# A change to a kernel

A Trainium2 kernel in raw Bass. Each change is traced through the code before it is run; then its result is given, and at the end why.

## The inputs

From the reference program:

~~~python
kernel_name = 'mk_adaln_d1_jaxref_r8_71baa8'
_drawn_inputs = setup_inputs
def setup_inputs(seed: int=0):
    np.random.seed(seed)
    _w = jnp.asarray
    def _L0_attn_setup():
        import jax, jax.numpy as jnp
        import numpy as np
        HIDDEN = 256
        KEY = 256
        EPS = 1e-05
        key = jax.random.key(seed)
        k1, k2, k3 = jax.random.split(key, 3)
        B, S = (4, 256)
        x = jax.random.normal(k1, (B, S, HIDDEN), dtype=jnp.float32)
        bq = 1.0 / np.sqrt(HIDDEN)
        qkv = jax.random.uniform(k2, (HIDDEN, KEY * 3), minval=-bq, maxval=bq, dtype=jnp.float32)
        bo = 1.0 / np.sqrt(KEY)
        o_proj = jax.random.uniform(k3, (KEY, HIDDEN), minval=-bo, maxval=bo, dtype=jnp.float32)
        gamma = jnp.ones((HIDDEN,), dtype=jnp.float32)
        beta = jnp.zeros((HIDDEN,), dtype=jnp.float32)
        return {'x': x, 'qkv': qkv, 'o_proj': o_proj, 'gamma': gamma, 'beta': beta}
    _L0_attn_in = _L0_attn_setup()
    def _L0_ffn_setup():
        import jax, jax.numpy as jnp
        import numpy as np
        TOP_K = 4
        key = jax.random.key(seed)
        ks = jax.random.split(key, 8)
        B, S, D, E, H, HS = (2, 256, 256, 16, 128, 512)
        scaled = lambda k, shape, fan: jax.random.normal(k, shape, jnp.float32) * fan ** (-0.5)
        return {'x': jax.random.normal(ks[0], (B, S, D), jnp.float32), 'w_router': scaled(ks[1], (D, E), D), 'we1': scaled(ks[2], (E, D, H), D), 'we3': scaled(ks[3], (E, D, H), D), 'we2': scaled(ks[4], (E, H, D), H), 'ws1': scaled(ks[5], (D, HS), D), 'ws3': scaled(ks[6], (D, HS), D), 'ws2': scaled(ks[7], (HS, D), HS)}
    _L0_ffn_in = _L0_ffn_setup()
    _L0_c = _w((lambda *s: np.random.randn(*s).astype(np.float32) * 0.05)(2, 256))
    _L0_wmod = _w((lambda *s: np.random.randn(*s).astype(np.float32) * 0.05)(256, 6 * 256) * 256 ** (-0.5))
    _d = {'L0_attn_x': _L0_attn_in['x'], 'L0_attn_qkv': _L0_attn_in['qkv'], 'L0_attn_o_proj': _L0_attn_in['o_proj'], 'L0_attn_gamma': _L0_attn_in['gamma'], 'L0_attn_beta': _L0_attn_in['beta'], 'L0_ffn_w_router': _L0_ffn_in['w_router'], 'L0_ffn_we1': _L0_ffn_in['we1'], 'L0_ffn_we3': _L0_ffn_in['we3'], 'L0_ffn_we2': _L0_ffn_in['we2'], 'L0_ffn_ws1': _L0_ffn_in['ws1'], 'L0_ffn_ws3': _L0_ffn_in['ws3'], 'L0_ffn_ws2': _L0_ffn_in['ws2'], 'L0_c': _L0_c, 'L0_wmod': _L0_wmod}
    _x0 = _d['L0_attn_x']
    _d['L0_attn_x'] = jax.random.normal(jax.random.fold_in(jax.random.key(seed), 1), (2, 1024, 256), dtype=_x0.dtype)
    del _x0
    return _d
def setup_inputs(seed=0):
    import zlib
    import numpy as np
    out = dict(_drawn_inputs(seed))
    spreads = {'L0_attn_gamma': (1.0, 0.6), 'L0_attn_beta': (0.0, 0.8)}
    factors = {'L0_attn_qkv': 5.127,
     'L0_attn_o_proj': 5.288,
     'L0_ffn_w_router': 3.585,
     'L0_ffn_we1': 3.366,
     'L0_ffn_we3': 3.273,
     'L0_ffn_we2': 3.227,
     'L0_ffn_ws1': 7.321,
     'L0_ffn_ws3': 6.899,
     'L0_ffn_ws2': 6.845}
    for name, (base, spread) in spreads.items():
        noise = np.random.default_rng([zlib.crc32(name.encode()), seed]).standard_normal(out[name].shape)
        drawn = base * np.exp(spread * noise) if base else spread * noise
        out[name] = jnp.asarray(drawn.astype(out[name].dtype))
    for name, factor in factors.items():
        out[name] = (out[name] * factor).astype(out[name].dtype)
    return out
~~~

## The kernel

This version passes the check below. Parts that the changes do not touch are left out, as marked.

~~~python
from contextlib import ExitStack
import concourse.bass as bass
from concourse import mybir
F32 = mybir.dt.float32
F32R = mybir.dt.float32r
I32 = mybir.dt.int32
U32 = mybir.dt.uint32
ALU = mybir.AluOpType
ACT = mybir.ActivationFunctionType
AX = mybir.AxisListType
PE_ENGINE, SP_ENGINE, DVE_ENGINE = mybir.EngineType.PE, mybir.EngineType.SP, mybir.EngineType.DVE
P = 128
D = 256
DC = D // P
B, S = 2, 1024
T = B * S
NT = S // P
TILES = B * NT
E = 16
TOPK = 4
# ... lines 21 to 24 left out
TB = 512
NB = T // TB
BT = TB // P
# ... lines 28 to 39 left out
ORDER = (0, 1, 2, 3, 4, 5, 8, 6, 9, 7, 10, 11, 12, 13, 14, 15)
AT = tuple(ORDER.index(tile) for tile in range(TILES))
# ... lines 42 to 51 left out
NTL = (T * TOPK - E) // P + E + 1
NPAIR = NTL // 2
UNITS_SH = NB * SH
RING = 4
# ... lines 56 to 60 left out
def loads_of(n):
    return sum(len(tiles_of(m)) for m in range(n % RING, n + 1, RING))
# ... lines 63 to 65 left out
RINGED = NPAIR - OWN
def own_loads():
    return sum(len(tiles_of(n)) for n in range(RINGED, NPAIR))
OWN_BEHIND = {5 + 3 * m: RINGED + m for m in range(OWN)}
# ... lines 70 to 75 stand in the diff
    return tile if tile < NT + BT else tile - NT - BT
UNITS_OF = [index // BT + 1 for index in (index_of(t) for t in range(TILES))]
UNITS = sum(UNITS_OF)
def units_of(t):
    first, i = sum(UNITS_OF[:t]), index_of(t)
# ... lines 81 to 84 left out
def token_runs():
# ... lines 86 to 90 left out
        else:
            runs.append([t, token, 1])
# ... lines 93 to 99 stand in the diff
def norms_of(s):
    if s < 0:
# ... lines 102 to 115 left out
def adaln_block(nc, x, qkv, o_proj, gamma, beta, w_router, we1, we3, we2, ws1, ws3, ws2, c_in, wmod, out):
# ... lines 117 to 119 left out
    with ctx:
        def sem(name):
            return ctx.enter_context(nc.semaphore(name))
        ORIGIN = (nc.sbuf_base + 31) // 32 * 32
        A, Bq, C, X1, HR = 0, 15360, 32768, 40960, 45056
        MISC = 49664
        free = [MISC]
        def at(name, where, shape, dt=F32):
            return nc.alloc_sbuf_tensor_at(name, list(shape), dt, offset=ORIGIN + 4 * where)
        def sb(name, shape, dt=F32):
            n = 1
            for m in shape[1:]:
                n *= m
            where = free[0]
            free[0] += (n + 7) // 8 * 8
            return at(name, where, shape, dt)
# ... lines 136 to 142 left out
        wmod_sb = at("wmod_sb", A + 2048, [P, DC, 6 * D])
# ... lines 144 to 147 left out
        xf = at("xf", A + 8704, [P, 2, DC, P])
        probs = at("probs", A + 9216, [P, 2, S])
# ... lines 150 to 156 stand in the diff
        w_hi_r = at("w_hi_routed", Bq + 3072, [P, E, WX], F32R)
        act_g = at("act_g", Bq + 15360, [P, 2, TB])
# ... lines 159 to 180 left out
        x1 = at("x1", X1, [P, TILES, D])
        hrow = at("hrow", HR, [P, TILES, ROW])
        hrow_i = hrow[:].bitcast(I32)
        empty = at("empty", HR + (TILES - 1) * ROW, [P, ROW])
        xs = at("xs", HR, [P, RING, 2, ROW])
        xs_own = [at(f"xs_own{n}", where, [P, ROW]) for n, where in enumerate(
# ... lines 187 to 192 stand in the diff
        gate_b = sb("gate_b", [P, B, D])
        ident = sb("ident", [P, P])
        ident_r = sb("ident_r", [P, P], F32R)
# ... lines 196 to 204 stand in the diff
        aside = at("aside", free[0] + 8 * E, [P, 2, NTL])
# ... lines 206 to 212 stand in the diff
        table_out = sb("table_out", [P, 1])
# ... lines 214 to 222 left out
        region = sb("region", [P, E])
# ... lines 224 to 230 stand in the diff
        above = sb("above", [P, BT, E])
# ... lines 232 to 235 left out
        in_group = sb("in_group", [P, E, 1])
# ... lines 237 to 239 left out
        over = at("over", free[0], [P, E, E])
# ... lines 241 to 273 left out
        ps = ctx.enter_context(nc.psum_tensor("ps", [P, 8, BANK], F32))
        X0, Y0, Y1, TR = 4, 6, 7, 6
# ... lines 276 to 281 left out
        LG_AT, RANK_AT, COUNT_AT = D, D + 4 * E, D + 8 * E
        def pv_side(t, at_, n):
            bank = Y1 if t == TILES - 1 else 2 * (t % 2) + 1
            return ps[:, bank, at_:at_ + n]
        s_ld_c, s_ld_cols, s_ld_qkv, s_ld_o, s_ld_wr = (sem(n) for n in (
            "ld_c", "ld_cols", "ld_qkv", "ld_o", "ld_wr"))
        s_ld_wmod = [sem(f"ld_wmod{n}") for n in range(3)]
# ... lines 289 to 296 stand in the diff
            "mod1", "gate_a_raw", "gate_a", "mod_cols", "gate_b_raw"))
        s_gb = sem("gate_b")
        s_table, s_eps = sem("act_table"), sem("eps")
        s_constr, s_wqk_mm, s_wvo_mm, s_wvo_raw, s_wvf = (sem(n) for n in (
            "const_r", "wqk_mm", "wvo_mm", "wvo_raw", "wvo_gated"))
        s_wqk, s_wvo_hi, s_wvo_lo = (sem(n) for n in ("wqk", "wvo_hi", "wvo_lo"))
        tl = {n: sem("t_" + n) for n in (
# ... lines 304 to 308 left out
        s_veps, s_rstd = sem("variance_eps"), sem("inverse_std")
        s_q, s_qhi, s_qlo = (sem(n) for n in ("query_mm", "query_hi", "query_lo"))
# ... lines 311 to 315 left out
        s_rt, s_shifted, s_rexp, s_lg_mm, s_rank_read = (sem(n) for n in (
            "router_chain", "shifted", "router_exp", "last_logits_mm", "rank_read"))
        s_chosen, s_carry, s_rank_mm, s_slots, s_tv, s_places_mm, s_places = (sem(n) for n in (
            "chosen", "carry", "rank_mm", "slots", "tile_values", "places_mm", "places"))
        s_empty, s_regions, s_ones2 = sem("empty_row"), sem("empty_regions"), sem("router_const")
        s_sent = sem("rows_sent")
        s_whi_s, s_wlo_s, s_whi_r, s_wlo_r = (sem(n) for n in (
            "w_hi_shared", "w_lo_shared", "w_hi_routed", "w_lo_routed"))
        s_ab, s_y, s_silu, s_g, s_gated, s_shared = (sem(n) for n in (
            "gate_up_mm", "down_mm", "silu", "g", "shared_gated", "shared_added"))
        s_xs = [sem(f"xs_loaded{n}") for n in range(RING)]
        s_own, s_kept = sem("own_places_loaded"), sem("ends_kept")
        s_back = [sem(f"y_sent{n}") for n in range(RING)]
        s_rxT, s_rxhi, s_rxlo, s_rgu, s_rsilu, s_rg, s_rgT, s_rghi, s_rglo, s_rdown, s_ry = (sem("r_" + n) for n in (
            "xT", "xhi", "xlo", "gate_up", "silu", "g", "gT", "ghi", "glo", "down", "y"))
        s_yin = [[sem(f"y_in{k}_{b}") for b in range(NB)] for k in (1, 2, 3)]
        s_mark_const, s_marks = sem("mark_const"), sem("marks")
        s_sum, s_scaled, s_done = sem("sums"), sem("rows_scaled"), sem("tiles_done")
        x_t = x.rearrange("b (i p) d -> b i p d", p=P)
        out_t = out.rearrange("b (i p) d -> (b i) p d", p=P)
        def load_routed(eng, first, end, sem_):
            for c in range(DC):
                rows = slice(c * P, (c + 1) * P)
                for w, to in ((we1, w1_at(c)), (we3, w3_at(c))):
                    eng.dma_start(w_raw_r[:, first:end, to:to + H],
                                  w[first:end, rows, :].rearrange("e p h -> p e h")).then_inc(sem_, 16)
            eng.dma_start(w_raw_r[:, first:end, W2:WX], we2[first:end].rearrange("e p d -> p e d")).then_inc(sem_, 16)
        def rows_of(n):
            if n < RINGED:
                return [xs[:, n % RING, i, :] for i in tiles_of(n)]
            return [xs_own[2 * (n - RINGED) + i][:] for i in tiles_of(n)]
        def rows_loaded(eng, n):
            if n < RINGED:
# ... lines 349 to 370 stand in the diff
            def empty_regions(first):
                regions = xg[0:E * CAP, :].rearrange("(e r) w -> r e w", r=CAP)
                sp.dma_start(regions[0:P, first:first + E // 4],
                             empty[:].rearrange("p (e w) -> p e w", e=1).broadcast_to((P, E // 4, ROW))
# ... lines 375 to 383 left out
            sp.wait_ge(s_gb_mm, B)
            sp.wait_ge(s_wvo_mm, 1)
            for c in range(DC):
                rows = slice(c * P, (c + 1) * P)
                sp.dma_start(w_raw_s[:, :, w1_at(c):w1_at(c) + H],
                             ws1[rows, :].rearrange("p (e h) -> p e h", h=H)).then_inc(s_ld_s, 16)
                sp.dma_start(w_raw_s[:, :, w3_at(c):w3_at(c) + H],
                             ws3[rows, :].rearrange("p (e h) -> p e h", h=H)).then_inc(s_ld_s, 16)
# ... lines 392 to 400 left out
            for n, (first, end) in enumerate(LOADS):
# ... lines 402 to 407 left out
                load_routed(sp, first, end, s_ld_w[n])
            sp.wait_ge(s_places, 3)
# ... lines 410 to 416 stand in the diff
                    row = sp.snap(of[i], min_val=0, max_val=XG_ROWS - P)
                    sp.dma_start(rows_of(n)[i], xg[bass.ds(row, P), :]).then_inc(loaded, 16)
            for n in range(RINGED):
                if n % 8 == 0:
                    sp.load(place, places[0:1, 2 * n:2 * n + 16])
                if n == 0:
                    sp.wait_ge(s_sent, 16 * TILES * TOPK)
                if n >= RING:
                    sp.wait_ge(s_rxlo, n - RING + 1)
                load_rows(n, place[2 * (n % 8):2 * (n % 8) + 2], s_xs[n % RING])
                if n in OWN_BEHIND:
                    m = OWN_BEHIND[n]
                    sp.load(own_place, places[0:1, 2 * m:2 * m + 2])
                    if m == RINGED:
                        sp.wait_ge(s_y, UNITS_FIRST)
# ... lines 432 to 440 stand in the diff
            for b in range(NB - 1):
                sp.wait_ge(s_done, b + 1)
                for t in range(b * BT, (b + 1) * BT):
# ... lines 444 to 454 stand in the diff
            nc.gpsimd.memset(ident[:], 1.0).then_inc(s_const, 1)
            nc.gpsimd.memset(mask_raw[:], 0.0).then_inc(s_const, 1)
            nc.gpsimd.memset(minus_half[:], -0.5).then_inc(s_const, 1)
            pool.wait_ge(s_const, 3)
            pool.wait_ge(s_eps, 1)
            nc.gpsimd.affine_select(out=ident[:], in_=ident[:], compare_op=ALU.is_equal, fill=0.0, base=0,
                                    pattern=[[-1, P]], channel_multiplier=1).then_inc(s_const, 1)
            nc.gpsimd.affine_select(out=mask_raw[:], in_=mask_raw[:], compare_op=ALU.is_ge, fill=MASKED,
                                    base=0, pattern=[[-1, P]], channel_multiplier=1).then_inc(s_const, 1)
            nc.gpsimd.memset(empty[:], 0.0).then_inc(s_empty, 1)
            def router_constants():
                nc.gpsimd.memset(ones[:], 1.0).then_inc(s_ones2, 1)
                nc.gpsimd.memset(earlier[:], 1.0).then_inc(s_ones2, 1)
                nc.gpsimd.memset(carry[:], 0.0).then_inc(s_ones2, 1)
# ... lines 469 to 548 left out
            for r in range(RING):
                nc.gpsimd.memset(sent_all[:, :, r:r + 1], 16.0 * loads_of(NPAIR - RING + r)).then_inc(s_mark_const, 1)
            send(TILES * TOPK - sent[0])
# ... lines 552 to 561 stand in the diff
                act.dma_start(wmod_sb[:, :, 2 * n * D:2 * (n + 1) * D],
                              wmod[:, 2 * n * D:2 * (n + 1) * D].rearrange("(c p) n -> p c n", p=P)
                              ).then_inc(s_ld_wmod[n], 16)
            tables = [0]
            def load_table(func):
                act.wait_ge(s_eps, 1)
                if tables[0]:
                    act.wait_ge(s_table, tables[0])
                nc.scalar.activation(table_out[:], eps[:], func).then_inc(s_table, 1)
# ... lines 571 to 578 stand in the diff
            act.wait_ge(s_const, 5)
            nc.scalar.activation(ident_r[:], ident[:], ACT.Copy).then_inc(s_constr, 1)
            nc.scalar.activation(mask_r[:], mask_raw[:], ACT.Copy).then_inc(s_constr, 1)
            act.wait_ge(s_wt_mm, 1)
            nc.scalar.activation(wT_sb[:, 0, :, :], ps[:, 6, :].rearrange("p (k c) -> p k c", k=DC), ACT.Copy
                                 ).then_inc(s_wt_a, 1)
# ... lines 585 to 590 stand in the diff
            def wvo_copy():
                act.wait_ge(s_wvo_mm, 1)
                nc.scalar.activation(wT_sb[:, 2, :, :], ps[:, 7, :].rearrange("p (c d) -> p c d", c=DC), ACT.Copy
                                     ).then_inc(s_wvo_raw, 1)
            def wvo_split(b):
                act.wait_ge(s_wvf, b + 1)
                nc.scalar.activation(wvo_hi[:, b, :, :], wT_sb[:, b, :, :], ACT.Copy).then_inc(s_wvo_hi, 1)
            def gate_a_copy():
                act.wait_ge(s_ga_mm, 2)
                nc.scalar.activation(mod_a[:, 1, 2 * D:3 * D], ps[:, 3, 0:D], ACT.Copy).then_inc(s_ga_raw, 1)
# ... lines 601 to 604 left out
            def split_shared(e):
                act.wait_ge(s_ld_s, 5 * 16)
                act.wait_ge(s_wvo_lo, B)
                nc.scalar.activation(w_hi_s[:, e, 0:W2], w_raw_s[:, e, 0:W2], ACT.Copy).then_inc(s_whi_s, 1)
            def split_routed(e):
                act.wait_ge(s_ld_w[LOAD_OF[e]], 5 * 16)
                done(act, "pv", TILES - 1)
                nc.scalar.activation(w_hi_r[:, e, :], w_raw_r[:, e, :], ACT.Copy).then_inc(s_whi_r, 1)
# ... lines 613 to 656 left out
            for s in range(FIRST, LAST + 1):
# ... lines 658 to 667 left out
                if 0 <= t < TILES:
                    for u, first, n in units_of(t):
# ... lines 670 to 672 left out
                        nc.scalar.activation(pT_hi[:, u % PT_RING, 0:n * P], ps[:, X0 + u % 2, 0:n * P],
                                             ACT.Copy).then_inc(tl["pthi"], 1)
# ... lines 675 to 684 left out
                t = s + 2
# ... lines 686 to 692 stand in the diff
                                                    scale=cols[:, 0, c:c + 1], bias=cols[:, 1, c:c + 1])
# ... lines 694 to 709 left out
                if 0 <= t < TILES:
                    if t in QUERY_FIRST:
                        act.wait_ge(s_q, t)
                        done(act, "scores", t - 2)
                        nc.scalar.activation(q_of(Q_HI, t), ps[:, Y1, D:2 * D], ACT.Copy).then_inc(s_qhi, 1)
# ... lines 715 to 763 left out
            def g_rows_hi(n):
                act.wait_ge(s_rgT, n + 1)
                nc.scalar.activation(gT_hi[:, n % 2].rearrange("p i t -> p (i t)"), ps[:, 2 + n % 2, 0:2 * P],
                                     ACT.Copy).then_inc(s_rghi, 1)
            def silu_rows(n):
                act.wait_ge(s_rgu, n + 1)
                nc.scalar.activation(r_silu[:, n % 2], ps[:, n % 2, :].rearrange("p (i w) -> p i w", i=2)[:, :, 0:H],
                                     ACT.Silu).then_inc(s_rsilu, 1)
# ... lines 772 to 780 stand in the diff
            for n in range(NPAIR + 2):
                if n < NPAIR:
# ... lines 783 to 791 left out
            for n in range(UNITS_FIRST + 1, UNITS_SH):
# ... lines 793 to 805 stand in the diff
                                      ).then_inc(s_wt_d, 1)
            def modulation1(b):
                dve.wait_ge(s_mod1_mm, b + 1)
                nc.vector.tensor_copy(mod_a[:, b, 0:D], ps[:, b, 0:D]).then_inc(s_mod1, 1)
                nc.vector.tensor_scalar(mod_a[:, b, D:2 * D], ps[:, b, D:2 * D], 1.0, None, ALU.add
                                        ).then_inc(s_mod1, 1)
            gates = [0]
            def gate(dst, src, tmp):
                def then(ins):
                    gates[0] += 1
                    ins.then_inc(s_gt, 1)
                then(nc.vector.tensor_scalar(tmp, src, 0.0, 2.0, ALU.is_ge, ALU.mult))
                if src is not dst:
                    then(nc.vector.tensor_scalar(dst, src, -1.0, GATE_FLOOR, ALU.mult, ALU.max))
                    dve.wait_ge(s_gt, gates[0])
                    then(nc.vector.scalar_tensor_tensor(out=dst, in0=src, scalar=GATE_FLOOR, in1=dst, op0=ALU.max,
                                                        op1=ALU.max))
                else:
                    dve.wait_ge(s_gt, gates[0])
                    then(nc.vector.scalar_tensor_tensor(out=dst, in0=dst, scalar=-1.0, in1=dst, op0=ALU.mult,
                                                        op1=ALU.max))
                    dve.wait_ge(s_gt, gates[0])
                    then(nc.vector.tensor_scalar(dst, dst, GATE_FLOOR, None, ALU.max))
                dve.wait_ge(s_gt, gates[0])
                return nc.vector.scalar_tensor_tensor(out=dst, in0=tmp, scalar=-1.0, in1=dst, op0=ALU.add,
                                                      op1=ALU.mult)
            def gate_a(b):
                dst = mod_a[:, b, 2 * D:3 * D]
# ... lines 834 to 894 left out
            def link(ins):
                chain[0] += 1
                ins.then_inc(s_rt, 1)
            def settle():
                dve.wait_ge(s_rt, chain[0])
# ... lines 900 to 910 left out
            def route_choose(g):
# ... lines 912 to 933 left out
                nc.vector.tensor_tensor(chosen[:], chosen[:], above[:], ALU.add).then_inc(s_chosen, 1)
            def route_count(g):
                dve.wait_ge(s_chosen, g + 1)
                link(nc.vector.tensor_tensor_scan(flat(nth), flat(reset_e), flat(chosen), 0.0, ALU.mult, ALU.add))
# ... lines 938 to 944 stand in the diff
                dve.wait_ge(s_rank_mm, g + 1)
                if g < NG - 1:
                    done(dve, "pv", RANKED_AT[g])
                src = ps[:, Y1, RANK_AT:RANK_AT + BT * E] if g == NG - 1 else pv_side(RANKED_AT[g], RANK_AT, BT * E)
# ... lines 949 to 977 left out
            def route_places():
                count, tiles_of, upto, from_, past, own, a1, a2 = (tb[:, n, :] for n in range(8))
# ... lines 980 to 1012 left out
                settle()
                link(nc.vector.tensor_scalar(tv[:, 4:5], tv[:, 4:5], 0.0, None, ALU.max))
                settle()
                link(nc.vector.scalar_tensor_tensor(out=tv[:, 5:6], in0=tv[:, 0:1], scalar=float(CAP), in1=tv[:, 4:5],
# ... lines 1017 to 1033 stand in the diff
                    return ps[first:end, Y0, n * NTL:(n + 1) * NTL]
                dve.wait_ge(s_places_mm, 1)
                for m in range(3):
                    nc.vector.tensor_copy(places[0:1, m * NTL:(m + 1) * NTL], column(m, 0, 1)).then_inc(s_places, 1)
# ... lines 1038 to 1052 left out
            def g_step(n):
                bank, whole = unit(n)
                dve.wait_ge(s_silu, n + 1)
                nc.vector.scalar_tensor_tensor(out=whole, in0=whole, scalar=1.0 / (TOPK + 1), in1=ps[:, bank + 1, :],
                                               op0=ALU.mult, op1=ALU.mult).then_inc(s_g, 1)
# ... lines 1058 to 1078 left out
            def add_place(b, k):
                y = whole(b)
                dve.wait_ge(s_yin[k - 1][b], 32 if k == 1 else 16)
                if k > 1:
                    summed()
                then(nc.vector.tensor_tensor(y[0], y[0], y[k], ALU.add))
# ... lines 1085 to 1117 left out
            def norm1_centred(c):
                done(dve, "stat1", c)
                done(dve, "resid", c - 2)
                done(dve, "xn", c - 2)
                if index_of(c) == 0:
                    dve.wait_ge(s_mod1, 2 * (row_of(c) + 1))
                nc.vector.scalar_tensor_tensor(out=h[:, c % 2, :], in0=x_in[:, c % 4, :],
                                               scalar=mv[:, 0, c % 4, 0:1], in1=mod_a[:, row_of(c), D:2 * D],
                                               op0=ALU.subtract, op1=ALU.mult).then_inc(tl["u"], 1)
            def norm1_scaled(c):
                inverted(dve, 1, c)
                done(dve, "u", c)
                nc.vector.scalar_tensor_tensor(out=h[:, c % 2, :], in0=h[:, c % 2, :],
                                               scalar=rstd[:, 0, c % 4:c % 4 + 1], in1=mod_a[:, row_of(c), 0:D],
                                               op0=ALU.mult, op1=ALU.add).then_inc(tl["h"], 1)
# ... lines 1133 to 1143 stand in the diff
            stats2(0)
            stats_end(2, 0, "shift2")
            norm1_centred(1)
# ... lines 1147 to 1300 left out
            def g_rows(n):
# ... lines 1302 to 1306 left out
                for i in tiles_of(n):
                    nc.vector.scalar_tensor_tensor(out=r_g[:, n % 2, i, :], in0=r_silu[:, n % 2, i, :],
                                                   scalar=ends[:, n, i, 1:2],
                                                   in1=ps[:, n % 2, i * D + H:(i + 1) * D], op0=ALU.mult,
                                                   op1=ALU.mult).then_inc(s_rg, 1)
            g_step(UNITS_FIRST)
# ... lines 1313 to 1318 stand in the diff
                    x_lo_rows(1)
                if n + 2 < NPAIR:
# ... lines 1321 to 1328 stand in the diff
            add_place(1, 2)
            add_place(2, 2)
            add_place(0, 3)
# ... lines 1332 to 1346 left out
        def _(pe):
            def split3(dst, w, x_, first, last):
                nc.tensor.matmul(dst, w[0], x_[0], start=first, stop=False)
                nc.tensor.matmul(dst, w[0], x_[1], start=False, stop=False)
# ... lines 1351 to 1368 stand in the diff
                    for c in range(DC):
# ... lines 1370 to 1375 stand in the diff
                for k in range(DC):
# ... lines 1377 to 1381 left out
            pe.wait_ge(s_wt_a, 2)
            pe.wait_ge(s_ld_o, 16)
            for c in range(DC):
                for k in range(DC):
                    last = nc.tensor.matmul(ps[:, 7, c * D:(c + 1) * D], wT_sb[:, 2, k, c * P:(c + 1) * P],
# ... lines 1387 to 1393 stand in the diff
            def modulation2():
                pe.wait_ge(s_ld_wmod[2], 16)
                for half in range(2):
                    for m in range(DC):
                        n0 = (3 + half) * D + m * P
# ... lines 1399 to 1427 left out
            def rank(g, to):
# ... lines 1429 to 1432 left out
                by_tile = to.rearrange("p (t e) -> p t e", e=E)
                nc.tensor.matmul(to, earlier[:], chosen[:].rearrange("p t e -> p (t e)"), start=True, stop=False)
                for t in range(BT - 1):
# ... lines 1436 to 1446 stand in the diff
                    last = nc.tensor.matmul(ps[:, Y0, n * NTL:(n + 1) * NTL], tv[:, what:what + 1].broadcast_to((P, P)),
                                            ident[:, 0:NTL], start=True, stop=True)
                last.then_inc(s_places_mm, 1)
            def gate_up(n):
# ... lines 1451 to 1456 left out
                first = unit(n)[0]
# ... lines 1458 to 1465 left out
            def down(n, tiles=range(BT)):
                b, e = divmod(n, SH)
                pe.wait_ge(s_g, n + 1)
                for j in tiles:
# ... lines 1470 to 1472 left out
                    tok = slice(j * P, (j + 1) * P)
                    last = nc.tensor.matmul(to, unit(n)[1][:, tok], w_raw_s[:, e, W2:WX],
                                            start=(e == 0 and b < NB - 1 and j % 2 == 0), stop=(e == SH - 1),
                                            skip_group_check=True)
# ... lines 1477 to 1483 stand in the diff
                                     skip_group_check=True)
            for s in range(FIRST, LAST + 1):
                if s == -1:
                    modulation1()
# ... lines 1488 to 1505 left out
                if 0 <= t < TILES:
# ... lines 1507 to 1517 left out
                    for first in range(0, i + 1, BT):
                        end = min(first + BT, i + 1)
                        dst = ps[:, 2 * (t % 2) + first // BT, :]
# ... lines 1521 to 1547 left out
                if 0 <= t < TILES:
# ... lines 1549 to 1551 left out
                    def values(bank):
                        done(pe, "xlo", t)
                        if index_of(t) == 0:
                            pe.wait_ge(s_wvo_lo, row_of(t) + 1)
                        for c in range(DC):
                            last = split3(ps[:, bank, 0:D], [m[:, c, :] for m in mine],
                                          (wvo_hi[:, row_of(t), c, :], wvo_lo[:, row_of(t), c, :]), c == 0, c == DC - 1)
                        return last
# ... lines 1560 to 1688 left out
            for n in range(NPAIR + 2):
# ... lines 1690 to 1697 left out
                if 0 <= n - 1 < NPAIR:
                    g_back(n - 1)
                if 0 <= n - 2:
                    rows_down(n - 2, of[n - 2])
# ... lines 1702 to 1708 stand in the diff
            down(UNITS_FIRST + 1)
            gate_up(UNITS_FIRST + 3)
            place_sum(3, False)
# ... lines 1712 to 1734 left out
~~~

## The check

Each version is built for the chip and then run in the instruction-level simulator with its race detector on. The run must end, and the outputs must be finite and agree with the reference within bounds. A version can fail by a data race, a semaphore race, a deadlock, NaN or inf, wrong values, a read of memory that it has not written, or a refusal by the build. The simulator fills memory that was never written with NaN and refuses most reads of bytes that still belong to an earlier tile.

## Change 1, to the kernel above

~~~diff
--- before.py
+++ after.py
@@ -70,6 +70,14 @@
 def kept(n):
     return sum(len(tiles_of(m)) for m in range(n + 1))
 TAIL = 3
+NG = TILES // BT
+GROUP_OF = [max(AT[b * BT:(b + 1) * BT]) // BT for b in range(NB)]
+ENDS = TOPK + NG - 1
+def end_of_place(k, b):
+    if k < TOPK - 1 or GROUP_OF[b] == NG - 1:
+        return k
+    return TOPK + GROUP_OF[b]
+ADDED_AHEAD = {NPAIR - 3: NB - 1, NPAIR - 2: 0, NPAIR - 1: 1}
 def slot_of(tile):
     if tile < NT:
         return tile
@@ -93,7 +101,6 @@
     return runs
 TOKEN_RUNS = token_runs()
 ROUTER_CONSTANTS = 10 + len(TOKEN_RUNS)
-NG = TILES // BT
 SENDS = {9: 4, 10: 4, 11: 4, 12: 4, 13: 4, 14: 4, 15: 4, 16: 4}
 RANKED_AT = (7, 11, 15)
 RESIDUAL_BY_VECTOR = 12
@@ -150,7 +157,8 @@
         mod_a = at("mod_a", A + 11264, [P, B, 3 * D])
         SCR = A + 13824
         gate_tmp = at("gate_tmp", SCR, [P, B, D])
-        silu_b = at("silu_b", SCR + 512, [P, B, DC, P])
+        rows_c = at("rows_c", SCR + 512, [B * DC, P])
+        rows_gb = at("rows_gb", SCR + 640, [2 * DC, P])
         mask_raw = at("mask_raw", SCR + 1280, [P, P])
         RP = A + 12800
         rpool = at("rpool", RP, [P, Bq + 17408 - RP], F32R)
@@ -187,6 +195,7 @@
             (C + 2560, C + 6144, C + 6144 + ROW, C + 6144 + 2 * ROW,
              *range(Bq + 15360, Bq + 15360 + 7 * ROW, ROW)))]
         y_sb = at("y_sb", HR + RING * 2 * ROW, [P, RING, 2, D])
+        y_own = at("y_own", HR, [P, RING, 2, D])
         y_in = [at(f"y_in{k}", where, [P, TILES, D]) for k, where in enumerate(
             (A + 6144, A + 6144 + TILES * D, Bq + 3072, Bq + 3072 + TILES * D))]
         mod_cols = sb("mod_cols", [P, B, 2, DC])
@@ -196,9 +205,10 @@
         MARKS = free[0]
         mask_r = sb("mask_r", [P, P], F32R)
         first_of = at("first_of", MARKS, [P, 1, NPAIR])
-        sent_all = at("sent_all", MARKS + 40, [P, TOPK, RING])
-        passed = at("passed", MARKS + 56, [P, TOPK, RING])
-        marks = at("marks", MARKS + 72, [P, TOPK, RING], I32)
+        sent_all = at("sent_all", MARKS + 40, [P, 1, RING])
+        passed = at("passed", MARKS + 48, [P, ENDS, RING])
+        marks = at("marks", MARKS + 80, [P, ENDS, RING], I32)
+        last_tile = at("last_tile", MARKS + 112, [P, ENDS, 1])
         earlier = sb("earlier", [P, P])
         ones = sb("ones", [P, P])
         tb = at("tb", free[0], [P, 8, E])
@@ -206,7 +216,7 @@
         dest = aside[:, 1, :].bitcast(I32)
         h2f = sb("h2f", [P, 2, DC, P])
         wr = sb("wr", [P, DC, E])
-        cols = sb("cols", [P, 4, DC])
+        cols = sb("cols", [P, 2, DC])
         silu_c = sb("silu_c", [P, B, DC])
         minus_half = sb("minus_half", [P, 1])
         eps = sb("eps", [P, 1])
@@ -224,7 +234,7 @@
         steps = sb("steps", [P, E])
         lane = sb("lane", [P, 1])
         slot_u = sb("slot_u", [P, TILES, TOPK], I32)
-        carry = sb("carry", [P, 2, E])
+        carry = sb("carry", [P, NG + 1, E])
         lg = sb("lg", [P, 2, BT, E])
         top8 = sb("top8", [P, BT, 8])
         ends = at("ends", free[0], [P, NPAIR, 2, 2])
@@ -289,8 +299,8 @@
         s_ld_s, s_ld_w = sem("ld_w_shared"), [sem(f"ld_w{n}") for n in range(len(LOADS))]
         s_x = [sem(f"x_loaded{n}") for n in range(4)]
         s_out = sem("out_stored")
-        s_const, s_ones, s_siluc, s_silub, s_gt, s_wt_mm, s_wt_a, s_wt_d = (sem(n) for n in (
-            "const", "ones", "siluc", "silub", "gate_chain", "wT_mm", "wT_act", "wT_dve"))
+        s_const, s_turned, s_siluc, s_gamma_beta, s_gt, s_wt_mm, s_wt_a, s_wt_d = (sem(n) for n in (
+            "const", "rows_turned", "siluc", "gamma_beta", "gate_chain", "wT_mm", "wT_act", "wT_dve"))
         s_mod1_mm, s_ga_mm, s_cols_mm, s_gb_mm = (sem(n) for n in (
             "mod1_mm", "gate_a_mm", "mod_cols_mm", "gate_b_mm"))
         s_mod1, s_ga_raw, s_ga, s_cols, s_gb_raw = (sem(n) for n in (
@@ -349,22 +359,25 @@
                 eng.wait_ge(s_xs[n % RING], 16 * loads_of(n))
             else:
                 eng.wait_ge(s_own, 16 * own_loads())
+        def y_of(n):
+            if n < NPAIR - RING:
+                return y_sb[:, n % RING]
+            return y_own[:, n - (NPAIR - RING)]
         def whole(b):
             return [m[:, b * BT:(b + 1) * BT, :] for m in y_in]
         block = ctx.enter_context(nc.Block())
         @block.sync
         def _(sp):
-            with nc.allow_non_contiguous_dma(reason="small column loads"):
-                sp.dma_start(cols[:, 2:2 + B, :], c_in.rearrange("b (c p) -> p b c", p=P)).then_inc(s_ld_c, 16)
+            sp.dma_start(rows_c[:], c_in.rearrange("b (c p) -> (b c) p", p=P)).then_inc(s_ld_c, 16)
             def token_tile(t):
                 done(sp, "resid", t - 4)
                 sp.dma_start(x_in[:, t % 4, :], x_t[row_of(t), index_of(t)]).then_inc(s_x[t % 4], 16)
+            token_tile(0)
             sp.dma_start(qkv_sb[:], qkv.rearrange("(c p) n -> p c n", p=P)).then_inc(s_ld_qkv, 16)
-            token_tile(0)
-            with nc.allow_non_contiguous_dma(reason="small column loads"):
-                sp.dma_start(cols[:, 0, :], gamma.rearrange("(c p) -> p c", p=P)).then_inc(s_ld_cols, 16)
-                sp.dma_start(cols[:, 1, :], beta.rearrange("(c p) -> p c", p=P)).then_inc(s_ld_cols, 16)
-            for t in range(1, 4):
+            token_tile(1)
+            sp.dma_start(rows_gb[0:DC, :], gamma.rearrange("(c p) -> c p", p=P)).then_inc(s_ld_cols, 16)
+            sp.dma_start(rows_gb[DC:2 * DC, :], beta.rearrange("(c p) -> c p", p=P)).then_inc(s_ld_cols, 16)
+            for t in range(2, 4):
                 token_tile(t)
             with nc.allow_non_contiguous_dma(reason="short rows"):
                 sp.dma_start(wr[:], w_router.rearrange("(c p) e -> p c e", p=P)).then_inc(s_ld_wr, 16)
@@ -410,7 +423,7 @@
             place = [nc.alloc_register(SP_ENGINE, f"place{n}") for n in range(16)]
             sp.wait_ge(s_marks, 1)
             counts = [[sp.value_load(marks[0:1, k, r:r + 1], min_val=32, max_val=16 * loads_of(NPAIR - RING + r))
-                       for r in range(RING)] for k in range(TOPK)]
+                       for r in range(RING)] for k in range(ENDS)]
             own_place = [nc.alloc_register(SP_ENGINE, f"own_place{n}") for n in range(2)]
             def load_rows(n, of, loaded):
                 for i in tiles_of(n):
@@ -432,9 +445,10 @@
                         sp.wait_ge(s_shared, UNITS_FIRST // SH)
                     load_rows(m, own_place, s_own)
             for k in range(TOPK):
-                for r in range(RING):
-                    sp.wait_ge(s_back[r], counts[k][r])
-                for b in (3, 0, 1, 2):
+                for b in (3, 0, 1, 2) if k < TOPK - 1 else range(NB):
+                    if b == 3 or k == TOPK - 1:
+                        for r in range(RING):
+                            sp.wait_ge(s_back[r], counts[end_of_place(k, b)][r])
                     first = (1 + k) * T + b * TB
                     sp.dma_start(whole(b)[k], yb[first:first + TB, :].rearrange("(p t) d -> p t d", t=BT)
                                  ).then_inc(s_yin[max(k, 1) - 1][b], 16)
@@ -444,11 +458,11 @@
                     sp.dma_start(out_t[t], x1[:, t, :]).then_inc(s_out, 16)
             for i in range(2):
                 sp.wait_ge(s_done, NB + i)
-                for t in range((2 * NB - 2 + i) * BT // 2, (2 * NB - 1 + i) * BT // 2):
-                    sp.dma_start(out_t[t], x1[:, t, :]).then_inc(s_out, 16)
+                two = slice((2 * NB - 2 + i) * BT // 2, (2 * NB - 1 + i) * BT // 2)
+                sp.dma_start(out_t[two].rearrange("t p d -> p t d"), x1[:, two, :]).then_inc(s_out, 16)
             for r in range(RING):
                 sp.wait_ge(s_back[r], 16 * loads_of(NPAIR - RING + r))
-            sp.wait_ge(s_out, 16 * TILES)
+            sp.wait_ge(s_out, 16 * (TILES - 2))
         @block.gpsimd
         def _(pool):
             nc.gpsimd.memset(eps[:], EPS).then_inc(s_eps, 1)
@@ -552,10 +566,12 @@
             for n in range(NPAIR):
                 r = n % RING
                 pool.wait_ge(s_ry, n + 1)
+                if n >= NPAIR - RING:
+                    pool.wait_ge(s_back[r], 16 * loads_of(n - RING))
                 for i in tiles_of(n):
                     nc.gpsimd.indirect_dma_start(
                         out=yb, out_offset=bass.IndirectOffsetOnAxis(ap=dest[:, 2 * n + i:2 * n + i + 1].bitcast(U32), axis=0),
-                        in_=y_sb[:, r, i, :], in_offset=None).then_inc(s_back[r], 16)
+                        in_=y_of(n)[:, i, :], in_offset=None).then_inc(s_back[r], 16)
         @block.scalar
         def _(act):
             def load_modulation(n):
@@ -571,8 +587,9 @@
                 tables[0] += 1
             load_modulation(0)
             load_table(ACT.Silu)
-            act.wait_ge(s_ld_c, 16)
-            nc.scalar.activation(silu_c[:], cols[:, 2:4, :], ACT.Silu).then_inc(s_siluc, 1)
+            act.wait_ge(s_turned, 1)
+            nc.scalar.activation(silu_c[:], ps[:, 3, D:D + B * DC].rearrange("p (b c) -> p b c", b=B), ACT.Silu
+                                 ).then_inc(s_siluc, 1)
             act.dma_start(o_sb[:], o_proj.rearrange("(c p) n -> p c n", p=P)).then_inc(s_ld_o, 16)
             load_modulation(1)
             load_modulation(2)
@@ -585,6 +602,9 @@
             act.wait_ge(s_wt_mm, 3)
             nc.scalar.activation(wT_sb[:, 2, :, :], ps[:, 5, :].rearrange("p (k c) -> p k c", k=DC), ACT.Copy
                                  ).then_inc(s_wt_a, 1)
+            act.wait_ge(s_turned, 2)
+            nc.scalar.activation(cols[:], ps[:, 3, D + B * DC:D + B * DC + 2 * DC].rearrange("p (w c) -> p w c", w=2),
+                                 ACT.Copy).then_inc(s_gamma_beta, 1)
             act.wait_ge(s_wqk_mm, 1)
             nc.scalar.activation(wqk[:], ps[:, 6, :].rearrange("p (c d) -> p c d", c=DC), ACT.Copy,
                                  scale=D ** -0.5).then_inc(s_wqk, 1)
@@ -686,7 +706,7 @@
                 if 0 <= t < TILES:
                     done(act, "xT", t)
                     if t == 0:
-                        act.wait_ge(s_ld_cols, 32)
+                        act.wait_ge(s_gamma_beta, 1)
                     done(act, "xlo", t - 2)
                     for c in range(DC):
                         last = nc.scalar.activation(xf[:, t % 2, c, :], ps[:, Y0, c * P:(c + 1) * P], ACT.Identity,
@@ -772,9 +792,9 @@
             def y_rows(n):
                 r = n % RING
                 act.wait_ge(s_rdown, n + 1)
-                if n >= RING:
+                if RING <= n < NPAIR - RING:
                     act.wait_ge(s_back[r], 16 * loads_of(n - RING))
-                nc.scalar.activation(y_sb[:, r].rearrange("p i d -> p (i d)"), ps[:, 4 + n % 2, :], ACT.Copy
+                nc.scalar.activation(y_of(n).rearrange("p i d -> p (i d)"), ps[:, 4 + n % 2, :], ACT.Copy
                                      ).then_inc(s_ry, 1)
             silu_step(UNITS_FIRST)
             x_hi(0)
@@ -793,13 +813,6 @@
                 silu_step(n)
         @block.vector
         def _(dve):
-            nc.vector.memset(silu_b[:], 1.0).then_inc(s_ones, 1)
-            dve.wait_ge(s_ones, 1)
-            dve.wait_ge(s_siluc, 1)
-            for b in range(B):
-                for c in range(DC):
-                    nc.vector.tensor_scalar(silu_b[:, b, c, :], silu_b[:, b, c, :], silu_c[:, b, c:c + 1], None,
-                                            ALU.mult).then_inc(s_silub, 1)
             def wT_copy():
                 dve.wait_ge(s_wt_mm, 2)
                 nc.vector.tensor_copy(wT_sb[:, 1, :, :], ps[:, 7, :].rearrange("p (k c) -> p k c", k=DC)
@@ -938,7 +951,7 @@
                 link(nc.vector.tensor_reduce(in_group[:], chosen[:].rearrange("p t e -> p e t"), AX.X, ALU.add))
                 settle()
                 link(nc.vector.tensor_tensor(picked[:], nth[:], chosen[:], ALU.mult))
-                nc.vector.tensor_tensor(carry[:, (g + 1) % 2, :], carry[:, g % 2, :], in_group[:, :, 0], ALU.add
+                nc.vector.tensor_tensor(carry[:, g + 1, :], carry[:, g, :], in_group[:, :, 0], ALU.add
                                         ).then_inc(s_carry, 1)
                 dve.wait_ge(s_carry, g + 1)
             def rank_read(g):
@@ -1017,17 +1030,31 @@
                                                     op0=ALU.mult, op1=ALU.add))
                 nc.vector.tensor_tensor(tv[:, 8:9], tv[:, 3:4], tv[:, 4:5], ALU.subtract).then_inc(s_tv, 1)
             def route_marks():
-                last = tb[:, 2, E - TOPK:E].rearrange("p (k n) -> p k n", n=1)
+                so_far = ps[:, Y1, COUNT_AT + E:COUNT_AT + E + NG - 1].rearrange("p (g m) -> p g m", m=1)
+                begun_of = over[:, 0:NG - 1, :]
+                link(nc.vector.tensor_tensor(begun_of, so_far.broadcast_to((P, NG - 1, E)),
+                                             steps[:].rearrange("p (g m) -> p g m", g=1).broadcast_to((P, NG - 1, E)),
+                                             ALU.is_gt))
+                link(nc.vector.tensor_copy(last_tile[:, 0:TOPK, 0], tb[:, 2, E - TOPK:E]))
+                settle()
+                link(nc.vector.tensor_reduce(last_tile[:, TOPK:ENDS, :], begun_of, AX.X, ALU.add))
+                settle()
+                link(nc.vector.tensor_scalar(last_tile[:, TOPK:ENDS, 0], last_tile[:, TOPK:ENDS, 0],
+                                             tb[:, 3, E - 1:E], None, ALU.add))
+                settle()
                 dve.wait_ge(s_mark_const, 1 + RING)
-                begun = over[:].rearrange("p a b -> p (a b)")[:, 0:TOPK * NPAIR]
-                link(nc.vector.tensor_tensor(begun.rearrange("p (k n) -> p k n", k=TOPK),
-                                             last.broadcast_to((P, TOPK, NPAIR)),
-                                             first_of[:].broadcast_to((P, TOPK, NPAIR)), ALU.is_gt))
-                settle()
-                link(nc.vector.tensor_reduce(passed[:], begun.rearrange("p (k r n) -> p k r n", k=TOPK, r=RING), AX.X,
-                                             ALU.add))
-                settle()
-                nc.vector.scalar_tensor_tensor(out=marks[:], in0=passed[:], scalar=32.0, in1=sent_all[:],
+                for first, end in ((0, TOPK), (TOPK, ENDS)):
+                    n = end - first
+                    begun = over[:].rearrange("p a b -> p (a b)")[:, 0:n * NPAIR]
+                    link(nc.vector.tensor_tensor(begun.rearrange("p (k n) -> p k n", k=n),
+                                                 last_tile[:, first:end, :].broadcast_to((P, n, NPAIR)),
+                                                 first_of[:].broadcast_to((P, n, NPAIR)), ALU.is_gt))
+                    settle()
+                    link(nc.vector.tensor_reduce(passed[:, first:end, :],
+                                                 begun.rearrange("p (k r n) -> p k r n", k=n, r=RING), AX.X, ALU.add))
+                    settle()
+                nc.vector.scalar_tensor_tensor(out=marks[:], in0=passed[:], scalar=32.0,
+                                               in1=sent_all[:].broadcast_to((P, ENDS, RING)),
                                                op0=ALU.mult, op1=ALU.min).then_inc(s_marks, 1)
             def route_tables():
                 def column(n, first=0, end=P):
@@ -1133,11 +1160,11 @@
             def stats2(c):
                 done(dve, "h", c)
                 stats(2, h[:, c % 2, :], c)
-            modulation1(0)
             stats1(0)
             stats_end(1, 0, "u")
+            modulation1(0)
+            norm1_centred(0)
             wT_copy()
-            norm1_centred(0)
             stats1(1)
             norm1_scaled(0)
             stats_end(1, 1, "u")
@@ -1313,6 +1340,8 @@
             x_lo_rows(0)
             shared_out(UNITS_FIRST // SH - 1)
             for n in range(NPAIR + 1):
+                if n in ADDED_AHEAD:
+                    add_place(ADDED_AHEAD[n], 1)
                 if n < NPAIR:
                     g_rows(n)
                 if n == 0:
@@ -1321,8 +1350,6 @@
                     x_lo_rows(n + 2)
                 if 0 <= n - 1:
                     g_rows_lo(n - 1)
-            add_place(0, 1)
-            add_place(1, 1)
             add_place(2, 1)
             add_place(0, 2)
             g_step(UNITS_FIRST + 1)
@@ -1351,18 +1378,24 @@
                 return nc.tensor.matmul(dst, w[1], x_[0], start=False, stop=last)
             def modulation(dst, n0, n1, b):
                 for c in range(DC):
-                    last = nc.tensor.matmul(dst, silu_b[:, b, c, :], wmod_sb[:, c, n0:n1], start=(c == 0),
-                                            stop=(c == DC - 1))
+                    last = nc.tensor.matmul(dst, silu_c[:, b, c:c + 1].broadcast_to((P, P)), wmod_sb[:, c, n0:n1],
+                                            start=(c == 0), stop=(c == DC - 1))
                 return last
-            def turning():
-                pe.wait_ge(s_const, 4)
-                for _ in range(9):
-                    nc.tensor.matmul(ps[:, X0, 0:P], ident[:], ident[:], start=True, stop=True)
-            turning()
-            pe.wait_ge(s_silub, 2)
+            def turning(count):
+                for _ in range(count):
+                    nc.tensor.matmul(ps[:, X0, 0:P], eps[:].broadcast_to((P, P)), eps[:].broadcast_to((P, P)),
+                                     start=True, stop=True)
+            def rows_turned(rows, at_):
+                nc.tensor.transpose(ps[:, 3, D + at_:D + at_ + 4], rows[:], ident[0:4, 0:4]).then_inc(s_turned, 1)
+            pe.wait_ge(s_eps, 1)
+            turning(4)
+            pe.wait_ge(s_const, 4)
+            pe.wait_ge(s_ld_c, 16)
+            rows_turned(rows_c, 0)
+            turning(2)
+            pe.wait_ge(s_siluc, 1)
             pe.wait_ge(s_ld_wmod[0], 16)
             modulation(ps[:, 0, :], 0, 2 * D, 0).then_inc(s_mod1_mm, 1)
-            pe.wait_ge(s_const, 5)
             pe.wait_ge(s_ld_qkv, 16)
             for m, bank in ((0, 6), (1, 7), (2, 5)):
                 for k in range(DC):
@@ -1370,6 +1403,8 @@
                         last = nc.tensor.transpose(ps[:, bank, k * D + c * P:k * D + (c + 1) * P],
                                                    qkv_sb[:, c, m * D + k * P:m * D + (k + 1) * P], ident[:])
                 last.then_inc(s_wt_mm, 1)
+            pe.wait_ge(s_ld_cols, 32)
+            rows_turned(rows_gb, B * DC)
             pe.wait_ge(s_wt_a, 1)
             pe.wait_ge(s_wt_d, 1)
             for c in range(DC):
@@ -1387,7 +1422,6 @@
                                             o_sb[:, k, :], start=(k == 0), stop=(k == DC - 1))
             last.then_inc(s_wvo_mm, 1)
             def modulation1():
-                pe.wait_ge(s_silub, 4)
                 modulation(ps[:, 1, :], 0, 2 * D, 1).then_inc(s_mod1_mm, 1)
             def gate_a():
                 modulation(ps[:, 3, 0:D], 2 * D, 3 * D, 1).then_inc(s_ga_mm, 1)
@@ -1436,11 +1470,13 @@
                     nc.tensor.matmul(by_tile[:, t + 1:, :], ones[:],
                                      chosen[:, t:t + 1, :].broadcast_to((P, BT - 1 - t, E)), start=False, stop=False,
                                      skip_group_check=True)
-                nc.tensor.matmul(by_tile, ones[:], carry[:, g % 2:g % 2 + 1, :].broadcast_to((P, BT, E)),
+                nc.tensor.matmul(by_tile, ones[:], carry[:, g:g + 1, :].broadcast_to((P, BT, E)),
                                  start=False, stop=True).then_inc(s_rank_mm, 1)
             def tile_places():
                 pe.wait_ge(s_carry, NG)
-                nc.tensor.matmul(ps[:, Y1, COUNT_AT:COUNT_AT + E], ones[:], carry[:, NG % 2, :], start=True, stop=True)
+                nc.tensor.matmul(ps[:, Y1, COUNT_AT:COUNT_AT + E], ones[:], carry[:, NG, :], start=True, stop=True)
+                nc.tensor.matmul(ps[:, Y1, COUNT_AT + E:COUNT_AT + E + NG - 1], ones[:],
+                                 carry[:, 1:NG, E - 1:E].rearrange("p g e -> p (g e)"), start=True, stop=True)
             def tile_values():
                 pe.wait_ge(s_tv, 1)
                 for n, what in enumerate((5, 7, 6, 8, 2)):
@@ -1477,7 +1513,10 @@
                 if BT - 1 in tiles or n == UNITS_SH - 1:
                     last.then_inc(s_y, 1)
             def place_sum(k, first):
-                pe.wait_ge(s_yin[max(k, 1) - 1][NB - 1], 32 if k < 2 else 16)
+                if k == 0:
+                    pe.wait_ge(s_sum, list(ADDED_AHEAD.values()).index(NB - 1) + 1)
+                else:
+                    pe.wait_ge(s_yin[k - 1][NB - 1], 16)
                 for j in range(BT):
                     nc.tensor.matmul(ps[:, 4 + j // 2, j % 2 * D:(j % 2 + 1) * D], ident[:],
                                      y_in[k][:, (NB - 1) * BT + j, :], start=(first and j % 2 == 0), stop=False,
@@ -1702,7 +1741,6 @@
             gate_up(UNITS_FIRST + 1)
             pe.wait_ge(s_ry, NPAIR)
             place_sum(0, True)
-            place_sum(1, False)
             place_sum(2, False)
             down(UNITS_FIRST)
             gate_up(UNITS_FIRST + 2)
~~~

### Trace

1. Hunks, in order.
- Constants: `NG`, `GROUP_OF`, `ENDS`, `end_of_place`, `ADDED_AHEAD`.
- `silu_b` goes; `rows_c` and `rows_gb` take its bytes. New `y_own` at `HR`.
- `sent_all`, `passed`, `marks` are moved or resized; `last_tile` is new. `cols` shrinks; `carry` grows to NG+1 rows.
- Semaphores `s_turned` and `s_gamma_beta` replace `s_ones` and `s_silub`.
- SP: row loads of c, gamma and beta, `ENDS` counts, new waits at place 3, paired output stores.
- Pool: `s_back` wait for the last four pairs. ACT: reads PSUM bank 3; `y_rows` uses `y_of`.
- DVE: broadcast block gone, carry rows, `route_marks` rewritten, start reordered, two adds moved ahead and a third, for block 3, new.
- PE: broadcast `silu_c`, new warm-up, two transposes, a count matmul, new `place_sum` wait.

2. Scratch bytes. `rows_c` holds SCR+512..640 and `rows_gb` SCR+640..768, inside the old `silu_b` span (512..1024) and below `mask_raw` at SCR+1280. With NTL = 63+16+1 = 80, NPAIR = 40 and ENDS = 7, the MARKS overlay is `first_of` 0..40, `sent_all` 40..44, `passed` 48..76, `marks` 80..108, `last_tile` 112..119. All lies inside the 128 words of `mask_r`. `carry` grows by 48 words.

3. Start of PE. `turning(4)` reads `eps` after `s_eps`. `rows_turned(rows_c, 0)` waits `s_const` 4 (ident) and `s_ld_c` 16, and turns [4,128] with a 4x4 identity into bank 3 [128,4]. Rows are (b c), and ACT views the result as `"p (b c) -> p b c"`: consistent. ACT waits `s_turned` 1; PE waits `s_siluc` 1, whose activation writes both batches' `silu_c`, before the first modulation. The removed `s_silub` 4 is therefore covered. The step-0 stationary operand has the form that `tv[...].broadcast_to((P, P))` already has.

4. Does the second transpose race with ACT's first read of bank 3? PE has passed `s_siluc` 1, which that read raises. For gamma and beta, `s_ld_cols` 32 counts both DMAs and ACT waits `s_turned` 2. The row order gamma c0,c1, beta c0,c1 matches `(w c)`. Next writer of bank 3 printed: `gate_a`. Its call site is left out. ACT's `cols` copy precedes its `s_wqk` increment, so anything behind a wait on that is ordered; the site itself cannot be checked.

5. Does the new start deadlock? ACT holds at `s_turned` 1 before issuing wmod loads 1 and 2, while load 0 is already issued. PE's first transpose needs only SP's first DMA and Pool. DVE reaches `modulation1(0)` needing `s_mod1_mm` 1, issued before PE needs `s_wt_d`. `norm1_centred(0)` follows it, so `s_mod1` reaches 2. No cycle.

6. Carry. Rows 0..4, and `router_constants` clears all of them. Trip g=0 writes row 1 from row 0; g=3 writes row 4 from row 3. `rank(g)` reads row g, and `tile_places` reads row 4 and rows 1..3 at column E-1. The `(g e)` merge has a size-1 last dim, step 16.

7. Who tells DVE that the count matmul is done? `tile_places` has no increment, as before; the printed function ends there. MATMULs complete in program order, and the extra one sits directly behind the old one, so whichever later increment ordered the old read orders this too. Its columns are 400..403 of bank 7. Its `start` clears only bits, and the finished counts stay.

8. Could PE write bank 7 while `route_marks` reads it? Formerly this function read nothing in PSUM. The bank choice of `unit` and `down`, and the call order, are left out. The routed rows cannot start: SP waits `s_marks` 1 before loading them. `tile_values` uses bank 6. Shared units in between remain unprinted, so this is the riskiest new read.

9. Marks values. Per group, tiles of expert 15 = number of `steps` below the running count, plus `tb[:,3,E-1:E]` (`from_`). PSUM supplies one tensor input only. `begun` is 160 then 120 words inside `over`'s 256, with a `settle()` between the reduce and the next write. Every new dependent pair is settled. ORDER gives AT for tiles 4..7 = 4,5,7,9 and tiles 8..11 = 6,8,10,11, so GROUP_OF = [0,2,2,3]. Place 3 uses marks rows 4, 6, 6, 3. Row 6 is the count after groups 0..2: right.

10. Registers: 28 counts + 16 + 2 = 46 on SP against 34 before. The Trainium skill does not say how many there are.

11. `y_own`. ROW = 4608/16 = 288; `xs` spans HR..HR+2304 and `y_own` HR..HR+2048. The 11 `xs_own` buffers put the own pairs at 34..39, so the ring ends at 33. `y_rows(36)` waits `s_rdown` 37, behind PE's transposes of pair 33 in program order. `y_sb` then serves n up to 35, with the ACT wait kept.

12. Do two pairs' sends now overlap on one `s_back[r]`? For n = 36..39 Pool waits `16 * loads_of(n - RING)` before sending, so intermediate counts still mean whole pairs. The warning that in-flight DMAs sharing a semaphore can fill each other's count is met. The cap for ring 3 (19 loads if the last pair has one tile) is 304.

13. Does the early add deadlock? At n=37 DVE runs `add_place(3, 1)` before `g_rows(37)` and `g_rows_lo(36)`, so only pairs up to 35 are sure to be sent. It needs place 1, that is tiles through expert 13. 8192 choices over 16 experts make about 72 tiles; through expert 13 about 63, pair 31. A hang needs over 72 tiles there, with at most 79 in all. The drawn router weights should give roughly even experts, so the margin is nine tiles. Steps n=38 and 39 are easier.

14. Sums. `list(ADDED_AHEAD.values())` = [3,0,1], so `place_sum(0)` waits `s_sum` 1, the increment of block 3's 0+1 sum. Dropping `place_sum(1)` avoids double counting. Places 2 and 3 wait 16 on their own semaphores. `add_place(0, 2)` settles through `summed()`.

15. Overlays of `y_in[3]` (Bq+7168..11264) lie on weights of experts up to 10, and the place-3 waits include all tiles through expert 14. Outputs: 12 stores + 2 = 14 = TILES-2, slices 12:14 and 14:16.

16. Weighing. No printed line shows a certain fault. The riskiest new access is the bank 7 read in `route_marks`; `sp.wait_ge(s_marks, 1)` closes it against the routed rows, and only unprinted shared units stay open. Behind it come the data-dependent early add and the register count. The forecast is a pass.

Verdict before the run: it passes the check (chance of passing: 77 in 100).

### Result

The version passed the check.

## Why change 1 passed

A near version failed with a semaphore race:

~~~text
SemaphoreRace: Pool (I-1946) increments semaphore 219:y_sent0 from 288 to 304 and is not ordered after SP (I-1115)'s wait for it >= 288, which can be met by Pool (I-1918) (incremented it to 272), Pool (I-1921) (incremented it to 288) and also by Pool (I-1921) (incremented it to 288) and this update: on hardware the wait may pass after either.
~~~

From that version to this one:

~~~diff
--- before.py
+++ after.py
@@ -567,4 +567,6 @@
                 r = n % RING
                 pool.wait_ge(s_ry, n + 1)
+                if n >= NPAIR - RING:
+                    pool.wait_ge(s_back[r], 16 * loads_of(n - RING))
                 for i in tiles_of(n):
                     nc.gpsimd.indirect_dma_start(
~~~

`y_own` gives pairs 36 to 39 fresh bytes, so `y_rows` now waits on `s_back` only for `RING <= n < NPAIR - RING`. That old wait had a second job. Through `s_ry` it also held back Pool's next send on the same semaphore.

The restored order is Pool's `if n >= NPAIR - RING:` with `pool.wait_ge(s_back[r], 16 * loads_of(n - RING))`. On ring 0, n = 36 waits for `16 * loads_of(32)`: nine pairs of two tiles, 18 loads, 288. Its first scatter then raises 288 to 304.

The near version differs only by lacking those two lines. Its message names that increment, Pool I-1946 taking `y_sent0` from 288 to 304, unordered after SP's wait for >= 288. I-1918 and I-1921 (to 272 and 288) are the preceding sends, likely pair 32's. The SP wait is likely one of the `counts[end_of_place(k, b)][r]` waits before a `yb` load.

The message gives the deciding rule: a wait is refused when it can also be met by an increment that it did not count and that is ordered neither after the wait nor after the increments that it counted. The Trainium skill's DMA page gives the hardware reason: engine completions of two DMAs in flight can together fill the count before the earlier one has landed. SP could then load stale `yb` rows; not run on a chip.

The trace in hindsight. The forecast was right. Step 12 decided it: it asked whether the sends of pairs 36 to 39 overlap on one `s_back[r]`, and closed that with the Pool wait the near version lacks. The last step ranked the bank 7 read as riskiest and left this one out of its weighing. Steps 4, 7 and 8 rested on left-out lines (the `gate_a` site, the later increment, the `unit` banks). Steps 11 and 12 inferred ROW and the split of own pairs from buffer sizes, and step 13 estimated tiles from even experts. The pass settles the register count of step 10 for the build, and for these inputs in the simulator the early add of step 13 and the bank 7 read. Other routings are not run.

To carry over. When a buffer gets fresh bytes and its reuse wait is dropped, check whether that wait also ordered a later DMA's increment of a shared semaphore after the increments that another engine's wait for an intermediate count counts.
